# A change to a kernel

A Trainium2 kernel in Tile for eight cores. Each change is traced through the code before it is run; then its result is given, and at the end why.

## The reference

~~~python
import numpy as np
import jax
import jax.numpy as jnp
def _softmax(x, axis=-1):
    return jax.nn.softmax(x, axis=axis)
def _gelu(x):
    return jax.nn.gelu(x, approximate=True)
def _silu(x):
    return jax.nn.silu(x)
def _sigmoid(x):
    return jax.nn.sigmoid(x)
def _layernorm(x, axis=-1, eps=1e-05):
    m = jnp.mean(x, axis=axis, keepdims=True)
    v = jnp.var(x, axis=axis, keepdims=True)
    return (x - m) / jnp.sqrt(v + eps)
def _scatter_add(tgt, idx, src, axis=0):
    return tgt.at[idx].add(src)
def _segment_sum(src, seg, n):
    return jax.ops.segment_sum(src, seg, n)
kernel_name = 'mk_adj_preln_d1_adj_r2_39692c'
def setup_float32(seed: int=0):
    np.random.seed(seed)
    _w = jnp.asarray
    def _rec_inputs():
        import jax
        import jax.numpy as jnp
        _gk = jax.random.key(0)
        x = -0.001547 + 1.001 * jax.random.normal(jax.random.fold_in(_gk, 1), (64, 128, 128), jnp.float32)
        _w = (1.0 + jnp.arange(128, dtype=jnp.float32)) ** (-0.5)
        _w = _w / _w.mean()
        _pij = jnp.clip(0.125 * _w[:, None] * _w[None, :], 0.0, 1.0)
        _a = jax.random.uniform(jax.random.fold_in(_gk, 2), (64, 128, 128)) < _pij
        _a = jnp.logical_or(_a, jnp.swapaxes(_a, -1, -2))
        _a = jnp.logical_or(_a, jnp.eye(128, dtype=bool))
        _af = _a.astype(jnp.float32)
        _af = _af * jax.random.uniform(jax.random.fold_in(_gk, 3), (64, 128, 128), jnp.float32, 0.05, 4.99997)
        adj = _af
        return (x, adj)
    x, adj = _rec_inputs()
    def _L0_gnn_setup():
        import jax, jax.numpy as jnp
        import numpy as np
        B, N, NAB, NF, NG = (8, 128, 128, 128, 64)
        CUTOFF = 5.0
        LN2 = float(np.log(2.0))
        def ssp(x):
            return jax.nn.softplus(x) - LN2
        key = jax.random.key(0)
        ks = jax.random.split(key, 12)
        r = jax.random.normal(ks[0], (B, N, NAB), dtype=jnp.float32)
        e = jax.random.uniform(ks[1], (B, N, N), dtype=jnp.float32) * CUTOFF
        A = (jax.random.uniform(ks[2], (B, N, N)) < 0.3).astype(jnp.float32)
        s = 0.05
        W1 = jax.random.normal(ks[3], (NF, NG), dtype=jnp.float32) * s
        b1 = jnp.zeros((NF,), jnp.float32)
        W2 = jax.random.normal(ks[4], (NF, NF), dtype=jnp.float32) * s
        b2 = jnp.zeros((NF,), jnp.float32)
        Wa = jax.random.normal(ks[5], (NF, NAB), dtype=jnp.float32) * s
        Wd1 = jax.random.normal(ks[6], (NAB, NF), dtype=jnp.float32) * s
        bd1 = jnp.zeros((NAB,), jnp.float32)
        Wd2 = jax.random.normal(ks[7], (NAB, NAB), dtype=jnp.float32) * s
        bd2 = jnp.zeros((NAB,), jnp.float32)
        return {'r': r, 'e': e, 'A': A, 'W1': W1, 'b1': b1, 'W2': W2, 'b2': b2, 'Wa': Wa, 'Wd1': Wd1, 'bd1': bd1, 'Wd2': Wd2, 'bd2': bd2}
    _L0_gnn_all = _L0_gnn_setup()
    _L0_gnn_in = {k: v for k, v in _L0_gnn_all.items() if k in ('W1', 'b1', 'W2', 'b2', 'Wa', 'Wd1', 'bd1', 'Wd2', 'bd2')}
    del _L0_gnn_all
    return {'x': x, 'adj': adj, 'L0_gnn_W1': _L0_gnn_in['W1'], 'L0_gnn_b1': _L0_gnn_in['b1'], 'L0_gnn_W2': _L0_gnn_in['W2'], 'L0_gnn_b2': _L0_gnn_in['b2'], 'L0_gnn_Wa': _L0_gnn_in['Wa'], 'L0_gnn_Wd1': _L0_gnn_in['Wd1'], 'L0_gnn_bd1': _L0_gnn_in['bd1'], 'L0_gnn_Wd2': _L0_gnn_in['Wd2'], 'L0_gnn_bd2': _L0_gnn_in['bd2']}
def reference_float32(x, adj, L0_gnn_W1, L0_gnn_b1, L0_gnn_W2, L0_gnn_b2, L0_gnn_Wa, L0_gnn_Wd1, L0_gnn_bd1, L0_gnn_Wd2, L0_gnn_bd2):
    import jax
    import jax.numpy as jnp
    def _L0_gnn_ref(r, e, A, W1, b1, W2, b2, Wa, Wd1, bd1, Wd2, bd2):
        import jax, jax.numpy as jnp
        import numpy as np
        B, N, NAB, NF, NG = (8, 128, 128, 128, 64)
        CUTOFF = 5.0
        LN2 = float(np.log(2.0))
        def ssp(x):
            return jax.nn.softplus(x) - LN2
        offsets = jnp.linspace(0.0, CUTOFF, NG, dtype=jnp.float32)
        width = offsets[1] - offsets[0]
        coeff = -0.5 / (width * width)
        diff = e[:, :, :, None] - offsets
        g = jnp.exp(coeff * diff * diff)
        h = ssp(jnp.einsum('bijg,fg->bijf', g, W1) + b1)
        Wf = jnp.einsum('bijf,gf->bijg', h, W2) + b2
        rf = jnp.einsum('bjd,fd->bjf', r, Wa)
        Am = A[:, :, :, None]
        Wf = Wf * Am
        y = jnp.einsum('bjf,bijf->bif', rf, Wf * Am)
        y = ssp(jnp.einsum('bif,df->bid', y, Wd1) + bd1)
        y = jnp.einsum('bid,ed->bie', y, Wd2) + bd2
        return y
    h = jnp.maximum(_layernorm(x, axis=-1), 0.0)
    x = x + _L0_gnn_ref(h, adj, adj, L0_gnn_W1, L0_gnn_b1, L0_gnn_W2, L0_gnn_b2, L0_gnn_Wa, L0_gnn_Wd1, L0_gnn_bd1, L0_gnn_Wd2, L0_gnn_bd2)
    return x
_drawn_inputs = setup_float32
def setup_float32(seed=0):
    import zlib
    import numpy as np
    out = dict(_drawn_inputs(seed))
    spreads = {'L0_gnn_b1': (0.0, 0.1),
     'L0_gnn_b2': (0.0, 0.1),
     'L0_gnn_bd1': (0.0, 0.346),
     'L0_gnn_bd2': (0.0, 0.1)}
    factors = {}
    for name, (base, spread) in spreads.items():
        noise = np.random.default_rng([zlib.crc32(name.encode()), seed]).standard_normal(out[name].shape)
        drawn = base * np.exp(spread * noise) if base else spread * noise
        out[name] = jnp.asarray(drawn.astype(out[name].dtype))
    for name, factor in factors.items():
        out[name] = (out[name] * factor).astype(out[name].dtype)
    return out
def setup_inputs():
    return {k: jnp.asarray(v).astype(jnp.bfloat16) for k, v in setup_float32(0).items()}
def reference(**inputs):
    out = reference_float32(**{k: v.astype(jnp.float32) for k, v in inputs.items()})
    return jax.tree.map(lambda v: v.astype(jnp.bfloat16), out)
~~~

## The kernel

This version passes the check below. Parts that the changes do not touch are left out, as marked.

~~~python
import contextlib
import math
import numpy as np
import ml_dtypes
from concourse import mybir
import concourse.bass as bass
AF = mybir.ActivationFunctionType
OP = mybir.AluOpType
BF = mybir.dt.bfloat16
F32 = mybir.dt.float32
I32 = mybir.dt.int32
ET = mybir.EngineType
NB = 8
LN2 = math.log(2.0)
WIDTH = 5.0 / 63.0
GSCALE = math.sqrt(0.5) / WIDTH
MAGIC = 8388608.0
CH = 7
NG = 5
NS = NG * CH
NV = NG * 128
TARGET = 105000
IF_EXTRA = 60000
ZS = (4, (1,))
PHASES = (17,)
HSB = 10
NSBUF = 26
ACT_SQ = ()
class Plan:
    LAT = {"T": 200, "A": 210, "V": 150, "G": 150, "D": 0}
    def __init__(self, rings, target):
        self.ops, self.wr, self.rings, self.target = [], {}, rings, target
        self.users, self.avail = {}, {}
    def arrive(self, tok, t):
        self.avail[tok] = t
    def op(self, engs, fn, rd=(), wr=(), ring=(), mode=None, after=(), extra=0):
        i = len(self.ops)
        deps = {}
        for t in rd:
            for w in self.wr.get(t, ()):
                deps[w] = True
            if t not in self.wr and t not in self.avail:
                raise KeyError(t)
            self.users.setdefault(t, []).append(i)
        for a in after:
            deps.setdefault(a, False)
        for t in wr:
            self.wr.setdefault(t, []).append(i)
            self.users.setdefault(t, []).append(i)
        base = max([self.avail.get(t, 0) for t in rd], default=0)
        for r, t, off in ring:
            if i not in self.users.setdefault(t, []):
                self.users[t].append(i)
        self.ops.append(dict(engs=engs, fn=fn, deps=deps, ring=ring, mode=mode, base=base, extra=extra, i=i))
        return i
    def run(self, ifop):
# ... lines 57 to 76 left out
        def dep_time(i, e):
            t = ops[i]["base"]
            for d, data in ops[i]["deps"].items():
                if not data:
                    t = max(t, start[d])
                elif eng[d] == e:
                    t = max(t, fin[d] + (0 if e == "T" else 110))
                else:
                    t = max(t, fin[d] + self.LAT[eng[d]])
            return t
# ... lines 87 to 102 left out
        while ready:
# ... lines 104 to 136 left out
            else:
                start[i], fin[i], eng[i] = s, s + d, e
                free[e] = s + d
                if e == "A" and ops[i]["mode"]:
                    mode = ops[i]["mode"]
            for r, tok, off in ops[i]["ring"]:
                queue[r].append(tok)
            ready.remove(i)
            for x in succ[i]:
# ... lines 146 to 149 left out
        assert len(order) == n
        order.sort(key=lambda i: (start[i], i))
        self.start, self.fin, self.eng = start, fin, eng
        return order
def input_shard_spec():
    return {
        "x": (("core_a", "core_b", "hbm"), None, None),
        "adj": (("core_a", "core_b", "hbm"), None, None),
    }
def kernel(tc, ins, outs):
# ... lines 160 to 165 left out
    cst_np[:, 0:128] = np.eye(128)
    cst_np[:, 128:256] = (ar[:, None] <= ar[None]) - 256.0 * np.eye(128)
    cst_np[:, 256:384] = ar[:, None] < ar[None]
    cst_np[0, 384:512] = ar
    cst_np[0, 512:768] = -16.0
    ln2_hi = float(np.float32(-LN2).astype(bf))
    cst_np[:, 768:896] = ln2_hi
    cst_np[:, 896:1024] = -LN2 - ln2_hi
    cst_d = nc.inline_tensor(cst_np.astype(bf), name="cst_bf")
    fc_np = np.zeros((128, 8), np.float32)
    fc_np[:, 0:NG] = 16.0 * (7 - 128.0 * np.arange(NG)[None])
    fc_np[:, NG] = -GSCALE * WIDTH * (ar % 64)
    fc_d = nc.inline_tensor(fc_np, name="cst_f32")
    sel_np = np.zeros((128, 2 * CH, 64), np.float32)
    for k in range(2 * CH):
        sel_np[(k // CH) * 8 + k % CH, k, :] = 1.0
    sel_d = nc.inline_tensor(sel_np.reshape(128, 2 * CH * 64).astype(bf), name="cst_sel")
    PARTS = ((0,), (1, 2), (3, 4))
    NSB = NSBUF
    P = Plan({"mm": 2, "z": 3, "y": 1, "key": 6, "gt": 10, "hs": HSB, "o": 6, "zs": 2, "sq": 4, "sq2": 3, "ch": 1, "S": NSB, "r0": 1,
              "rT": 1}, TARGET)
    with (
        tc.sbuf_pool(name="const", bufs=1) as cp,
        tc.sbuf_pool(name="scat", bufs=NSB) as sp,
        tc.sbuf_pool(name="hbuf", bufs=3) as hp,
        tc.psum_pool(name="psA", bufs=2) as psA,
        tc.psum_pool(name="psZ", bufs=3) as psZ,
        tc.psum_pool(name="psY", bufs=1) as psY,
        tc.manual_schedule(engines={ET.PE, ET.Activation, ET.DVE, ET.Pool}),
    ):
        E = {"T": nc.tensor, "A": nc.scalar, "V": nc.vector, "G": nc.gpsimd}
        def copy(e, dst, src):
            (nc.scalar.copy if e == "A" else E[e].tensor_copy)(dst, src)
        warm = cp.tile([128, 1], BF, name="warm")
        nc.vector.memset(warm[:], 0.0)
        ones = cp.tile([128, 128], BF, name="ones")
        nc.vector.memset(ones[:], 1.0)
        adjN = [cp.tile([128, 4, 128], BF, name=f"adjN{gm}") for gm in range(2)]
        cst = cp.tile([128, 384], BF, name="cst")
        cst2 = cp.tile([128, 640], BF, name="cst2")
        fc = cp.tile([128, 8], F32, name="fc")
# ... lines 207 to 209 left out
        nc.sync.dma_start(out=adjN[1][:], in_=adj[4:8].rearrange("b i j -> i b j"))
        nc.scalar.dma_start(out=cst2[:], in_=cst_d[:, 384:1024])
        nc.scalar.activation(warm[:], warm[:], AF.Derivative_Erf)
        xN = cp.tile([128, NB, 128], BF, name="xN")
        nc.sync.dma_start(out=xN[:], in_=x.rearrange("b i j -> i b j"))
        wraw = cp.tile([128, 5, 128], BF, name="wraw")
# ... lines 216 to 219 left out
        sel = cp.tile([128, 2 * CH * 64], BF, name="sel")
        nc.sync.dma_start(out=sel[:], in_=sel_d[:, :])
        bcol = cp.tile([128, 2], BF, name="bcol")
        for n, k in enumerate(("b1", "bd1")):
            nc.sync.dma_start(out=bcol[:, n : n + 1], in_=ins["L0_gnn_" + k].rearrange("(p o) -> p o", o=1))
        brow = cp.tile([1, 2, 128], BF, name="brow")
        for n, k in enumerate(("b2", "bd2")):
            nc.sync.dma_start(out=brow[:, n, :], in_=ins["L0_gnn_" + k].rearrange("(o f) -> o f", o=1))
        xR = cp.tile([128, 2, 512], BF, name="xR")
# ... lines 229 to 231 left out
        )
        for t, v in (("adj0", 2600), ("adj1", 3600), ("cst", 2900), ("fc", 3700), ("xN", 5100), ("cst2", 5600),
                     ("wraw", 6600), ("sel", 8200), ("bcol", 8300), ("brow", 9200), ("xR", 10500)):
            P.arrive(t, v)
        ident = cst[:, 0:128]
        Upm = cst[:, 128:256]
        Ust = cst[:, 256:384]
        rowl = cst2[:, 0:128]
        rowr = cst2[:, 128:384]
        nln2 = (cst2[:, 384:512], cst2[:, 512:640])
        goff = fc[:, 0:NG]
        offb = fc[:, NG : NG + 1]
        iota = cp.tile([128, NV], F32, name="iota")
        X = [cp.tile([128, 4, 256], BF, name=f"X{gm}") for gm in range(2)]
        Pm = [cp.tile([128, NV], BF, name=f"Pm{b}") for b in range(NB)]
        nz = [cp.tile([128, 4, 128], BF, name=f"nz{gm}") for gm in range(2)]
        nch, nm1, nsq, nmid, b16, tot, ovf, sd, vv = (
            cp.tile([128, NB], F32, name=k) for k in ("nch", "nm1", "nsq", "nmid", "b16", "tot", "ovf", "sd", "vv")
        )
        nchb = cp.tile([128, NB], BF, name="nchb")
        rel = cp.tile([128, NB, NG], BF, name="rel")
        novf = cp.tile([128, 1], F32, name="novf")
        keep = cp.tile([128, 1], F32, name="keep")
        novi = cp.tile([128, 1], I32, name="novi")
        st = cp.tile([128, NB, 6], F32, name="st")
        mv = cp.tile([128, NB, 2], F32, name="mv")
        kc = [[cp.tile([128, 4, len(p), 8], F32, name=f"kc{gm}_{n}") for n, p in enumerate(PARTS)] for gm in range(2)]
        Dm = [[cp.tile([128, 4, 128], BF, name=f"Dm{gm}_{g}") for g in range(NG)] for gm in range(2)]
        A2P = [[cp.tile([128, 4, 128], BF, name=f"A2P{gm}_{g}") for g in range(NG)] for gm in range(2)]
        eT = [[cp.tile([128, 4, 128], BF, name=f"eT{gm}_{n}") for n in range(len(PARTS))] for gm in range(2)]
        part_of = {g: (n, p.index(g)) for n, p in enumerate(PARTS) for g in p}
        bc = cp.tile([128, 2], F32, name="bc")
        wT = cp.tile([128, 5, 128], BF, name="wT")
        W1T, W2T, WaT, Wd1T, Wd2T = (wT[:, n, :] for n in range(5))
        brep = cp.tile([128, 2, 128], F32, name="brep")
        xb = cp.tile([128, 2, 4, 128], F32, name="xb")
        iot = xb[:].rearrange("p g k e -> p (g k e)")[:, 0:NV].bitcast(I32)
        rf, rfb, A2T = (
            [cp.tile([128, 4, 128], BF, name=f"{k}{gm}") for gm in range(2)] for k in ("rf", "rfb", "A2T")
        )
        rfP = [[cp.tile([128, 4, 128], BF, name=f"rfP{gm}_{g}") for g in range(NG)] for gm in range(2)]
        yden = cp.tile([128, 2, 512], BF, name="yden")
        every = [cp.tile([128, 8, 512], BF, name="every")] * 2
        mine = [cp.tile([128, 4, 128], BF, name=f"mine{gm}") for gm in range(2)]
        ysb = cp.tile([128, 4, 128], BF, name="ysb")
        sfin = cp.tile([128, 4, 128], BF, name="sfin")
        H = {}
        P.op({"G": 606}, lambda e: nc.gpsimd.iota(iot, pattern=[[1, NV]], base=0, channel_multiplier=0), wr=["iot"])
        P.op({"G": 656, "V": 400}, lambda e: E[e].tensor_copy(iota[:], iot), rd=["iot"], wr=["iota"])
        for gm in range(2):
            for n in range(len(PARTS)):
                P.op({"G": 455}, lambda e, gm=gm, n=n: nc.gpsimd.memset(eT[gm][n][:], 0.0), wr=[f"eT0{gm}{n}"])
        P.op({"G": 125}, lambda e: nc.gpsimd.tensor_copy(bc[:], bcol[:]), rd=["bcol"], wr=["bc"])
        P.op({"G": 881}, lambda e: nc.gpsimd.memset(yden[:], 0.0), wr=["yden"])
        def startup(gm):
            bs = slice(4 * gm, 4 * gm + 4)
            def t_nz(e):
                nc.vector.tensor_scalar(nz[gm][:], adjN[gm][:], 0.0, None, OP.not_equal)
            P.op({"V": 202}, t_nz, [f"adj{gm}"], [f"nz{gm}"])
            def t_dg(e):
                H["dg", gm] = psZ.tile([128, 4], F32, name="dg", tag="z")
                for b4 in range(4):
                    nc.tensor.matmul(
                        H["dg", gm][:, b4 : b4 + 1], nz[gm][:, b4, :], ones[:, 0:1], start=True, stop=True
                    )
            P.op({"T": 110}, t_dg, [f"nz{gm}"], [("dg", gm)], [("z", ("dg", gm), 0)])
            def t_nch(e):
                nc.vector.tensor_scalar(nch[:, bs], H["dg", gm][:], float(CH // 2), 1.0 / CH, OP.add, OP.mult)
                nc.vector.tensor_scalar(nch[:, bs], nch[:, bs], MAGIC, None, OP.add)
                nc.vector.tensor_scalar(nchb[:, bs], nch[:, bs], MAGIC, None, OP.subtract)
            P.op({"V": 470}, t_nch, [("dg", gm)], [f"nchb{gm}"])
            def t_dc(e):
                H["dc", gm] = psA.tile([128, 4, 128], F32, name="dc", tag="mm")
                for b4 in range(4):
                    nc.tensor.matmul(H["dc", gm][:, b4, :], nz[gm][:, b4, :], Upm, start=True, stop=True)
            P.op({"T": 430}, t_dc, [f"nz{gm}", "cst"], [("dc", gm)], [("mm", ("dc", gm), 0)])
            def t_aT(e):
                H["aT", gm] = psA.tile([128, 4, 128], BF, name="aT", tag="mm")
                for b4 in range(4):
                    nc.tensor.transpose(H["aT", gm][:, b4, :], adjN[gm][:, b4, :], ident)
            P.op({"T": 430}, t_aT, [f"adj{gm}", "cst"], [("aT", gm)], [("mm", ("aT", gm), 0)])
            def t_ch(e):
                H["ch", gm] = cp.tile([128, 4, 128], F32, name="ch")
                nc.scalar.activation(H["ch", gm][:], H["dc", gm][:], AF.Copy, bias=MAGIC + 52.0, scale=1.0 / CH)
            P.op({"A": 478}, t_ch, [("dc", gm)], [("ch", gm)], [("ch", ("ch", gm), 0)])
            def t_X0(e):
                copy(e, X[gm][:, :, 0:128], H["aT", gm][:])
            P.op({"A": 478, "V": 331}, t_X0, [("aT", gm)], [f"Xe{gm}"])
            def t_A2T(e):
                if e == "A":
                    nc.scalar.activation(A2T[gm][:], H["aT", gm][:], AF.Square)
                else:
                    E[e].tensor_tensor(A2T[gm][:], X[gm][:, :, 0:128], X[gm][:, :, 0:128], OP.mult)
            P.op({"V": 335, "G": 1107}, t_A2T, [f"Xe{gm}"], [f"A2T{gm}"])
            def t_bps(e):
                t = H["bps", gm] = psZ.tile([128, 2, 4], F32, name="bps", tag="z")
                nc.tensor.matmul(t[:, 0, :], Ust, nchb[:, bs], start=True, stop=True)
                nc.tensor.matmul(t[:, 1, :], ones[:], nchb[:, bs], start=True, stop=True)
            P.op({"T": 60}, t_bps, [f"nchb{gm}", "cst"], [("bps", gm)], [("z", ("bps", gm), 0)])
            def t_n1(e):
                nc.vector.tensor_scalar(nm1[:, bs], nchb[:, bs], -1.0, None, OP.add)
                nc.vector.tensor_tensor(nsq[:, bs], nchb[:, bs], nchb[:, bs], OP.mult)
            P.op({"V": 150}, t_n1, [f"nchb{gm}"], [f"nm1{gm}"])
            def t_mid(e):
                t = H["bps", gm]
                nc.vector.scalar_tensor_tensor(nmid[:, bs], t[:, 0, :], -2.0, nm1[:, bs], OP.mult, OP.subtract)
            P.op({"V": 75}, t_mid, [("bps", gm), f"nm1{gm}"], [f"nmid{gm}"])
            def t_b16(e):
                nc.vector.tensor_scalar(b16[:, bs], H["bps", gm][:, 0, :], 16.0, None, OP.mult)
                nc.vector.tensor_copy(tot[:, bs], H["bps", gm][:, 1, :])
            P.op({"V": 140}, t_b16, [("bps", gm)], [f"b16{gm}"])
            def t_rel(e):
                nc.vector.tensor_tensor(
                    rel[:, bs, :], b16[:, bs].unsqueeze(2).to_broadcast([128, 4, NG]),
                    goff.unsqueeze(1).to_broadcast([128, 4, NG]), OP.add,
                )
            P.op({"V": 85}, t_rel, [f"b16{gm}", "fc"], [f"rel{gm}"])
            def t_ord1(e):
                nc.vector.tensor_scalar(H["ch", gm][:], H["ch", gm][:], MAGIC, 9.0, OP.subtract, OP.mult)
            P.op({"V": 335}, t_ord1, [("ch", gm)], [("ch9", gm)])
            def t_ord2(e):
                nc.vector.tensor_tensor(X[gm][:, :, 128:256], H["ch", gm][:], H["dc", gm][:], OP.add)
            P.op({"V": 602}, t_ord2, [("ch9", gm), ("ch", gm), ("dc", gm)], [f"Xw{gm}"])
            for lo, hi, da, dv in ((0, 128, 293, 163), (128, NV, 613, 263)):
                for b in range(4 * gm, 4 * gm + 4):
                    def t_sq(e, b=b, lo=lo, hi=hi):
                        t = H["sq", b, lo] = cp.tile([128, hi - lo], BF, name=f"sq{min(lo, 1)}", bufs=3 if lo else 4)
                        nc.scalar.activation(t[:], iota[:, lo:hi], AF.Square, bias=nmid[:, b : b + 1], scale=2.0)
                    rg = "sq" if lo == 0 else "sq2"
                    P.op({"A": da}, t_sq, ["iota", f"nmid{gm}"], [("sq", b, lo)], [(rg, ("sq", b, lo), 0)])
                    def t_hot(e, b=b, lo=lo, hi=hi):
                        nc.vector.tensor_scalar(
                            Pm[b][:, lo:hi], H["sq", b, lo][:], nsq[:, b : b + 1], None, OP.is_lt
                        )
                    P.op({"V": dv}, t_hot, [("sq", b, lo), f"nm1{gm}"], [f"Pm{b}{lo}"])
        startup(0)
        startup(1)
        def t_ovf(e):
            nc.vector.tensor_scalar(ovf[:], tot[:], NV + 0.5, None, OP.is_gt, OP.add, accum_out=novf[:])
            nc.vector.tensor_scalar(keep[:], novf[:], 0.5, None, OP.is_lt)
            nc.vector.tensor_copy(novi[:], novf[:])
        P.op({"V": 460}, t_ovf, ["b160", "b161"], ["ovf"])
        for b in range(NB):
            P.op({"V": 202}, lambda e, b=b: nc.vector.bn_stats(st[:, b, :], xN[:, b, :]), ["xN"], [f"st{b}"])
            P.op({"V": 75}, lambda e, b=b: nc.vector.bn_aggr(mv[:, b, :], st[:, b, :]), [f"st{b}"], [f"mv{b}"])
        half = cp.tile([128, NB], F32, name="half")
        P.op({"G": 50}, lambda e: nc.gpsimd.memset(half[:], -0.5), wr=["half"])
        P.op({"V": 73}, lambda e: nc.vector.tensor_scalar(vv[:], mv[:, :, 1], 1e-5, None, OP.add),
             [f"mv{b}" for b in range(NB)], ["vv"])
        P.op({"G": 1619}, lambda e: nc.gpsimd.tensor_tensor(sd[:], vv[:], half[:], OP.pow), ["vv", "half"], ["sd"])
        def t_w(e):
            H["wps"] = psZ.tile([128, 5, 128], BF, name="wps", tag="z")
            for n in range(5):
                nc.tensor.transpose(H["wps"][:, n, :], wraw[:, n, :], ident)
        P.op({"T": 330}, t_w, ["wraw", "cst"], ["wps"], [("z", "wps", 0)])
        def t_w1(e):
            nc.scalar.activation(wT[:, 0, :], H["wps"][:, 0, :], AF.Copy, scale=math.sqrt(math.pi) / 2.0)
        P.op({"A": 158}, t_w1, ["wps"], ["W1"])
        P.op({"A": 478, "V": 331}, lambda e: copy(e, wT[:, 1:5, :], H["wps"][:, 1:5, :]), ["wps"], ["W"])
        def t_bpp(e):
            bpp = H["bpp"] = psZ.tile([128, 2, 128], F32, name="bpp", tag="z")
            for n, wt in enumerate((W2T, Wd2T)):
                nc.tensor.matmul(bpp[:, n, :], nln2[0], wt, start=True, stop=False)
                nc.tensor.matmul(bpp[:, n, :], nln2[1], wt, start=False, stop=False)
                nc.tensor.matmul(bpp[:, n, :], ones[0:1, :], brow[0:1, n, :], start=False, stop=True)
        P.op({"T": 600}, t_bpp, ["W", "brow", "cst2"], ["bpp"], [("z", "bpp", 0)])
        P.op({"A": 264, "V": 331}, lambda e: copy(e, brep[:], H["bpp"][:]), ["bpp"], ["brep"])
        for gm in range(2):
            bs = slice(4 * gm, 4 * gm + 4)
            def t_norm(e, gm=gm):
                t = H["r0", gm] = cp.tile([128, 4, 128], BF, name="r0", bufs=1)
                for b4 in range(4):
                    b = 4 * gm + b4
                    nc.vector.tensor_scalar(
                        t[:, b4, :], xN[:, b, :], mv[:, b, 0:1], sd[:, b : b + 1], OP.subtract, OP.mult
                    )
            P.op({"V": 410}, t_norm, ["xN", "sd"] + [f"mv{b}" for b in range(NB)], [("r0", gm)], [("r0", ("r0", gm), 0)])
            def t_rT(e, gm=gm):
                t = H["ptx", gm] = psZ.tile([128, 4, 128], BF, name="ptx", tag="z")
                for b4 in range(4):
                    nc.tensor.transpose(t[:, b4, :], H["r0", gm][:, b4, :], ident)
            P.op({"T": 264}, t_rT, [("r0", gm)], [("ptx", gm)], [("z", ("ptx", gm), 0)])
            def t_relu(e, gm=gm):
                t = H["rT", gm] = cp.tile([128, 4, 128], BF, name="rT", bufs=1)
                if e == "A":
                    nc.scalar.activation(t[:], H["ptx", gm][:], AF.Relu)
                else:
                    nc.vector.tensor_scalar(t[:], H["ptx", gm][:], 0.0, None, OP.max)
            P.op({"A": 478, "V": 331}, t_relu, [("ptx", gm)], [("rT", gm)], [("rT", ("rT", gm), 0)])
            def t_prf(e, gm=gm):
                t = H["prf", gm] = psZ.tile([128, 4, 128], F32, name="prf", tag="z")
                for b4 in range(4):
                    nc.tensor.matmul(t[:, b4, :], H["rT", gm][:, b4, :], WaT, start=True, stop=True)
            P.op({"T": 264}, t_prf, [("rT", gm), "W"], [("prf", gm)], [("z", ("prf", gm), 0)])
            P.op({"A": 478, "V": 598}, lambda e, gm=gm: copy(e, rf[gm][:], H["prf", gm][:]), [("prf", gm)], [f"rf{gm}"])
            def t_rfb(e, gm=gm):
                E[e].tensor_tensor(
                    rfb[gm][:], rf[gm][:], brep[:, 0, :].unsqueeze(1).to_broadcast([128, 4, 128]), OP.mult
                )
            P.op({"V": 602, "G": 1107}, t_rfb, [f"rf{gm}", "brep"], [f"rfb{gm}"])
            def t_xb(e, gm=gm):
                E[e].tensor_tensor(
                    xb[:, gm], xR[:, gm].rearrange("p (k e) -> p k e", k=4),
                    brep[:, 1, :].unsqueeze(1).to_broadcast([128, 4, 128]), OP.add,
                )
            P.op({"V": 602, "G": 1107}, t_xb, ["xR", "brep"], [f"xb{gm}"])
        def dense(gm, yd, pd, z):
            gd, hd = (mine[k][:].rearrange("p k e -> p (k e)") for k in range(2))
            od = ysb
            with tc.For_i(0, 128) as pp:
# ... lines 442 to 446 left out
                nc.tensor.matmul(pd[:, 1, :], W1T[0:64, :], gd[0:64, :], start=True, stop=True)
                nc.scalar.activation(hd, pd[:, 1, :], AF.Softplus, bias=bc[:, 0:1])
                for b4 in range(4):
                    nc.tensor.matmul(z[:, b4, :], hd[:, 128 * b4 : 128 * b4 + 128], W2T, start=True, stop=True)
                nc.vector.tensor_tensor(od[:], z[:], rf[gm][:], OP.mult)
                for b4 in range(4):
                    nc.tensor.matmul(yd[:, b4, i], od[:, b4, :], A2T[gm][:, b4, i], start=True, stop=True)
# ... lines 454 to 456 left out
            nc.vector.tensor_copy(yv, z[:])
            nc.vector.tensor_tensor(yv, yd[:], yv, OP.add)
        def t_if(e):
            flag = nc.values_load(novi[0:1, 0:1], min_val=0, max_val=NB)
            with tc.If(flag > 0):
                yd = psY.tile([128, 4, 128], F32, name="yd", tag="y")
                pd = psA.tile([128, 2, 512], F32, name="pd", tag="mm")
                z = psZ.tile([128, 4, 128], F32, name="zd", tag="z")
                for gm in range(2):
                    dense(gm, yd, pd, z)
        def gather(gm, g):
            n, gi = part_of[g]
            lo = 0 if g == 0 else 128
            for bp in range(2):
                bs = slice(2 * bp, 2 * bp + 2)
                key, pg = ("key", gm, g, bp), ("pg", gm, g, bp)
                def views(t):
                    return t[:].rearrange("p b i -> p (b i)").bitcast(BF).rearrange("p (b i t) -> p b i t", b=2, t=2)
                def t_pg(e, bp=bp, pg=pg):
                    t = H[pg] = psZ.tile([128, 2, 2, 128], F32, name="pg", tag="z")
                    pm = [Pm[4 * gm + 2 * bp + bb][:, 128 * g : 128 * g + 128] for bb in range(2)]
                    for bb in range(2):
                        nc.tensor.matmul(
                            t[:, :, bb, :], pm[bb], X[gm][:, 2 * bp + bb, :].rearrange("p (k i) -> p k i", k=2),
                            start=bb == 0, stop=False,
                        )
                    for bb in range(2):
                        b = 4 * gm + 2 * bp + bb
                        nc.tensor.matmul(
                            t[:, 1, bb, :], pm[bb], rel[:, b, g : g + 1].to_broadcast([128, 128]),
                            start=False, stop=False,
                        )
                    nc.tensor.matmul(t[:, 1], rowl, rowr, start=False, stop=True)
                b0 = 4 * gm + 2 * bp
                P.op({"T": 600}, t_pg, [f"Xe{gm}", f"Xw{gm}", f"rel{gm}", "cst2", f"Pm{b0}{lo}", f"Pm{b0 + 1}{lo}"],
                     [pg], [("z", pg, 0)])
                def t_key(e, key=key, pg=pg):
                    t = H[key] = cp.tile([128, 2, 128], F32, name="key", bufs=6)
                    nc.vector.tensor_scalar(
                        t[:].bitcast(I32), H[pg][:, 1].bitcast(I32), -2147483648, None, OP.bitwise_or
                    )
                P.op({"V": 331}, t_key, [pg], [("k0", key)], [("key", key, 0)])
                def t_low(e, key=key, pg=pg):
                    copy(e, views(H[key])[:, :, :, 0], H[pg][:, 0])
                P.op({"A": 264}, t_low, [("k0", key), pg], [key])
                def t_sq(e, key=key, pg=pg, bs=bs):
                    kv = views(H[key])
                    if e == "A":
                        nc.scalar.activation(A2P[gm][g][:, bs, :], H[pg][:, 0], AF.Square)
                    else:
                        E[e].tensor_tensor(A2P[gm][g][:, bs, :], kv[:, :, :, 0], kv[:, :, :, 0], OP.mult)
                if (gm, g, bp) in ACT_SQ:
                    P.op({"A": 264}, t_sq, [pg], [f"A2P{gm}{g}"])
                else:
                    P.op({"V": 331, "G": 681}, t_sq, [key], [f"A2P{gm}{g}"])
                for bb in range(2):
                    def t_max(e, key=key, bp=bp, bb=bb):
                        nc.vector.max(kc[gm][n][:, 2 * bp + bb, gi, :], H[key][:, bb, :])
                    P.op({"V": 202}, t_max, [key], [f"kc{gm}{n}"])
                def t_dm(e, key=key, bs=bs):
                    copy(e, Dm[gm][g][:, bs, :], views(H[key])[:, :, :, 1])
                P.op({"V": 331, "G": 336, "A": 264}, t_dm, [key], [f"Dm{gm}{g}"])
        def etrans(gm, n):
            m = 8 * len(PARTS[n])
            def t_pt(e):
                t = H["pt", gm, n] = psZ.tile([m, 4, 128], BF, name="pt", tag="z")
                for b4 in range(4):
                    ev = kc[gm][n][:, b4].rearrange("p g s -> p (g s)").bitcast(BF)
                    nc.tensor.transpose(t[:, b4, :], ev.rearrange("p (s t) -> p s t", t=2)[:, :, 0], ident)
            P.op({"T": 264}, t_pt, [f"kc{gm}{n}"], [("pt", gm, n)], [("z", ("pt", gm, n), 0)])
            P.op({"A": 478, "V": 331}, lambda e: copy(e, eT[gm][n][0:m], H["pt", gm, n][:]),
                 [("pt", gm, n), f"eT0{gm}{n}"], [f"eT{gm}{n}"])
        def gather_rf(gm, g):
            lo = 0 if g == 0 else 128
            def t_pf(e):
                t = H["pf", gm, g] = psZ.tile([128, 4, 128], F32, name="pf", tag="z")
                for b4 in range(4):
                    nc.tensor.matmul(
                        t[:, b4, :], Pm[4 * gm + b4][:, 128 * g : 128 * g + 128], rf[gm][:, b4, :],
                        start=True, stop=True,
                    )
            P.op({"T": 264}, t_pf, [f"rf{gm}"] + [f"Pm{4 * gm + b4}{lo}" for b4 in range(4)], [("pf", gm, g)],
                 [("z", ("pf", gm, g), 0)])
            P.op({"A": 478, "V": 598}, lambda e: copy(e, rfP[gm][g][:], H["pf", gm, g][:]), [("pf", gm, g)],
                 [f"rfP{gm}{g}"])
        for gm in range(2):
            for n, p in enumerate(PARTS):
                for g in p:
# ... lines 545 to 548 left out
        def part_units(gm):
            u = []
            for n, p in enumerate(PARTS):
                u += [((gm, n, s), (gm, n, s + 1)) for s in range(0, len(p) * CH - 1, 2)]
            return u
        cross = [((0, 0, CH - 1), (1, 0, CH - 1))]
        u1 = part_units(1)
        units = part_units(0) + cross + u1
        NU = len(units)
        def slot_of(t):
            gm, n, s = t
            return gm, PARTS[n][s // CH], s % CH
        last = {}
        def chain(kind, i):
            a = [last[kind]] if kind in last else []
            last[kind] = i
            return a
        def unit_group(us, phase):
            key = ("gt", us[0])
            def t_pa(e):
                t = H["pa", us[0]] = psA.tile([128, 2, 512], F32, name="pa", tag="mm")
                for d, u in enumerate(us):
                    (ga, na, sa), (gb, nb, sb) = units[u]
                    if ga == gb:
# ... lines 573 to 575 left out
                        )
                    else:
                        for h, (gg, nn, ss) in enumerate(units[u]):
                            nc.tensor.matmul(
# ... lines 580 to 587 left out
            def t_g(e):
                t = H[key] = cp.tile([128, 2, 512], BF, name="gt", bufs=10)
                nc.scalar.activation(
                    t[:, 0 : len(us), :], H["pa", us[0]][:, 0 : len(us), :], AF.Derivative_Erf, bias=offb, scale=GSCALE
                )
            return P.op({"A": 144 + 427 * len(us)}, t_g, [("pa", us[0]), "fc"], [key], [("gt", key, 0)],
                        mode="erf", after=phase)
        def expand(us, phase):
            gk = ("gt", us[0])
            def t_ph(e):
                for u in us:
                    H["ph", u] = psA.tile([128, 2, 512], F32, name="ph", tag="mm")
                for d, u in enumerate(us):
                    for h in range(2):
                        sl = slice(64 * h, 64 * h + 64)
                        nc.tensor.matmul(H["ph", u][:, h, :], W1T[sl, :], H[gk][sl, d, :], start=True, stop=True)
# ... lines 604 to 607 left out
            for u in us:
                def t_sp(e, u=u):
                    H["hs", u] = hp.tile([128, 2, 512], BF, name="hs", bufs=HSB)
                    nc.scalar.activation(H["hs", u][:], H["ph", u][:], AF.Softplus, bias=bc[:, 0:1])
# ... lines 612 to 614 left out
        def slot(u, h):
# ... lines 616 to 618 left out
            def t_eq(e):
                H["S", t] = sp.tile([128, 4, 128], BF, name="S")
                nc.vector.tensor_scalar(H["S", t][:], Dm[gm][g][:], -1.0 - s, None, OP.is_equal)
# ... lines 622 to 624 left out
            def t_mul(e):
                E[e].tensor_tensor(H["S", t][:], H["S", t][:], A2P[gm][g][:], OP.mult)
            P.op({"V": 335, "G": 1107}, t_mul, [("eq", t), f"A2P{gm}{g}"], [("S", t)])
            def t_z(e):
                H[zt] = psZ.tile([128, 4, 128], F32, name="z", tag="z")
                for b4 in range(4):
                    nc.tensor.matmul(
                        H[zt][:, b4, :], H["hs", u][:, h, 128 * b4 : 128 * b4 + 128], W2T, start=True, stop=True
                    )
            i = P.op({"T": 264}, t_z, [("hs", u), "W", f"rfP{gm}{g}"], [zt], [("z", zt, 0)], after=[last["z"]] if "z" in last else [])
            last["z"] = i
            oc = [last["o"]] if "o" in last else []
            if (2 * u + h) % ZS[0] in ZS[1]:
                def t_zs(e):
                    H["zs", t] = hp.tile([128, 4, 128], BF, name="zs", bufs=2)
                    nc.scalar.copy(H["zs", t][:], H[zt][:])
                P.op({"A": 478}, t_zs, [zt], [("zs", t)], [("zs", ("zs", t), 0)])
                def t_o(e):
                    H[ot] = hp.tile([128, 4, 128], BF, name="o", bufs=6)
                    nc.vector.tensor_tensor(H[ot][:], H["zs", t][:], rfP[gm][g][:], OP.mult)
                P.op({"V": 335}, t_o, [("zs", t), f"rfP{gm}{g}"], [ot], [("o", ot, 0)], after=oc)
            else:
                def t_o(e):
                    H[ot] = hp.tile([128, 4, 128], BF, name="o", bufs=6)
                    nc.vector.tensor_tensor(H[ot][:], H[zt][:], rfP[gm][g][:], OP.mult)
                P.op({"V": 602}, t_o, [zt, f"rfP{gm}{g}"], [ot], [("o", ot, 0)], after=oc)
            last["o"] = len(P.ops) - 1
            def t_y(e):
                if ("y", gm) not in H:
                    y = H["y", gm] = psY.tile([128, 4, 128], F32, name="yps", tag="y")
                    for b4 in range(4):
                        nc.tensor.matmul(y[:, b4, :], rfb[gm][:, b4, :], A2T[gm][:, b4, :], start=b4 == 0, stop=False)
                    H["cnt", gm] = 0
                H["cnt", gm] += 1
                for b4 in range(4):
                    nc.tensor.matmul(
                        H["y", gm][:, b4, :], H[ot][:, b4, :], H["S", t][:, b4, :],
                        start=False, stop=H["cnt", gm] == NS and b4 == 3,
                    )
            first = gm not in ycount
            ycount[gm] = ycount.get(gm, 0) + 1
            i = P.op({"T": 528 if first else 264}, t_y, [ot, ("S", t)] + ([f"rfb{gm}", f"A2T{gm}"] + [("ysb", 0)] * gm if first else []),
                     [("y", gm)], [("y", ("y", gm), 0)] if first else [],
                     after=[last[("y", gm)]] if ("y", gm) in last else [])
            last[("y", gm)] = i
        ycount = {}
        def finish(gm):
            def t_ysb(e):
                nc.vector.scalar_tensor_tensor(
                    ysb[:], H["y", gm][:], keep[:], yden[:, gm, :].rearrange("p (b i) -> p b i", b=4),
                    OP.mult, OP.add,
                )
            P.op({"V": 663}, t_ysb, [("y", gm), "IF"], [("ysb", gm)])
            def t_y1(e):
                H["y1", gm] = psZ.tile([128, 4, 128], F32, name="y1", tag="z")
                nc.tensor.matmul(H["y1", gm][:], Wd1T, ysb[:], start=True, stop=True)
            P.op({"T": 262}, t_y1, [("ysb", gm)], [("y1", gm)], [("z", ("y1", gm), 0)])
            def t_s(e):
                nc.scalar.activation(sfin[:], H["y1", gm][:], AF.Softplus, bias=bc[:, 1:2])
            P.op({"A": 571}, t_s, [("y1", gm), "bc"], [("s", gm)], mode="sp", after=erfs[-1])
            def t_y2(e):
                y2 = H["y2", gm] = psZ.tile([128, 4, 128], F32, name="y2", tag="z")
                sv = sfin[:].rearrange("p b (i k) -> p b i k", k=4)
                for k in range(4):
                    for b4 in range(4):
                        nc.tensor.matmul(
                            y2[32 * b4 : 32 * b4 + 32, k, :], sv[:, b4, :, k], Wd2T,
                            start=True, stop=True, tile_position=(0, 32 * b4),
                        )
            P.op({"T": 500}, t_y2, [("s", gm)], [("y2", gm)], [("z", ("y2", gm), 0)])
            def t_mine(e):
                nc.vector.tensor_tensor(mine[gm][:], H["y2", gm][:], xb[:, gm], OP.add)
            P.op({"V": 602}, t_mine, [("y2", gm), f"xb{gm}"], [("mine", gm)])
            def t_send(e):
                with tc.collective(replica_groups=[list(range(8))], shared_outs=[every[gm][:]], sems=1) as cc:
                    (recv,) = cc.sems
                    cc.remote_dma_broadcast_einops(
                        every[gm][:], mine[gm][:].rearrange("p k e -> p (k e)"), remote_sem=recv,
                        repeat="R p f -> S p R f",
                    )
                    cc.wait_inc(recv, 16, acquire=[every[gm][:]])
                nc.sync.dma_start(
                    out=out.rearrange("(r g b) (i k) e -> g (b i) r (k e)", r=8, g=2, k=4)[gm], in_=every[gm][:]
                )
            P.op({"G": 1500}, t_send, [("mine", gm)], [("sent", gm)], extra=(18000, 9000)[gm])
        rds = ["ovf", "W", "W1", "bc", "fc", "yden", "adj0", "adj1"]
        rds += [f"{k}{gm}" for k in ("rf", "rfb", "A2T") for gm in range(2)]
        ifop = P.op({"T": 0}, t_if, rds, ["IF"], [("mm", "IFm", 0), ("z", "IFz", 0), ("y", "IFy", 0)], extra=IF_EXTRA)
        erfs, sps = [], []
        lo = 0
        for np_, cut in enumerate(PHASES + (NU,)):
            prev = sps[-1] if sps else []
            pairs = [list(range(a, min(a + 2, cut))) for a in range(lo, cut, 2)]
            erfs.append([unit_group(us, prev) for us in pairs])
            sps.append([i for us in pairs for i in expand(us, erfs[-1])])
            lo = cut
        for u in range(NU):
            for h, t in enumerate(units[u]):
# ... lines 723 to 730 left out
~~~

## The check

Each version is built for the chip and then run in the instruction-level simulator with its race detector on. The run must end, and the outputs must be finite and agree with the reference within bounds. A version can fail by a data race, a semaphore race, a deadlock, NaN or inf, wrong values, a read of memory that it has not written, or a refusal by the build. The simulator fills memory that was never written with NaN and refuses most reads of bytes that still belong to an earlier tile. Tile gives a tile its slot at its first write; tiles of one tag take their slots in the order in which the code first writes them, while other ready work may be reordered; a deadlock over slots is found when the kernel is built. The race detector takes semaphore waits and drains, with what follows from them, as order. Queue order serves between TensorE's matmuls and transposes, except in the row-tile case below; on another engine it does not order a compute instruction's write after an earlier compute instruction's read, whatever the distance. It also counts as data races, when nothing orders them, two engines on one PSUM bank and 32-partition quadrant, reads included; two matmuls from different row tiles of one tiling mode into one bank and quadrant; and two Pool instructions in which different Q7 cores both read or both write the same 16 partitions, the cores being counted from each operand's start partition. A wait on an engine's compute instruction covers its earlier compute instructions. Most reads of SBUF or PSUM bytes last written under another tensor's name are refused, padding included.

## Change 1, to the kernel above

~~~diff
--- before.py
+++ after.py
@@ -182,7 +182,7 @@
     sel_d = nc.inline_tensor(sel_np.reshape(128, 2 * CH * 64).astype(bf), name="cst_sel")
     PARTS = ((0,), (1, 2), (3, 4))
     NSB = NSBUF
-    P = Plan({"mm": 2, "z": 3, "y": 1, "key": 6, "gt": 10, "hs": HSB, "o": 6, "zs": 2, "sq": 4, "sq2": 3, "ch": 1, "S": NSB, "r0": 1,
+    P = Plan({"mm": 2, "z": 3, "y": 1, "key": 6, "gt": 10, "hs": HSB, "o": 6, "zs": 2, "sq": 2, "sq2": 2, "ch": 1, "S": NSB, "r0": 1,
               "rT": 1}, TARGET)
     with (
         tc.sbuf_pool(name="const", bufs=1) as cp,
@@ -243,10 +243,11 @@
         offb = fc[:, NG : NG + 1]
         iota = cp.tile([128, NV], F32, name="iota")
         X = [cp.tile([128, 4, 256], BF, name=f"X{gm}") for gm in range(2)]
-        Pm = [cp.tile([128, NV], BF, name=f"Pm{b}") for b in range(NB)]
+        PmP = [[cp.tile([128, 2, NV], BF, name=f"Pm{gm}_{bp}") for bp in range(2)] for gm in range(2)]
+        Pm = [PmP[b // 4][b % 4 // 2][:, b % 2, :] for b in range(NB)]
         nz = [cp.tile([128, 4, 128], BF, name=f"nz{gm}") for gm in range(2)]
-        nch, nm1, nsq, nmid, b16, tot, ovf, sd, vv = (
-            cp.tile([128, NB], F32, name=k) for k in ("nch", "nm1", "nsq", "nmid", "b16", "tot", "ovf", "sd", "vv")
+        nch, nm1, rn2, nmid, b16, tot, ovf, sd, vv = (
+            cp.tile([128, NB], F32, name=k) for k in ("nch", "nm1", "rn2", "nmid", "b16", "tot", "ovf", "sd", "vv")
         )
         nchb = cp.tile([128, NB], BF, name="nchb")
         rel = cp.tile([128, NB, NG], BF, name="rel")
@@ -295,11 +296,14 @@
                         H["dg", gm][:, b4 : b4 + 1], nz[gm][:, b4, :], ones[:, 0:1], start=True, stop=True
                     )
             P.op({"T": 110}, t_dg, [f"nz{gm}"], [("dg", gm)], [("z", ("dg", gm), 0)])
-            def t_nch(e):
-                nc.vector.tensor_scalar(nch[:, bs], H["dg", gm][:], float(CH // 2), 1.0 / CH, OP.add, OP.mult)
-                nc.vector.tensor_scalar(nch[:, bs], nch[:, bs], MAGIC, None, OP.add)
-                nc.vector.tensor_scalar(nchb[:, bs], nch[:, bs], MAGIC, None, OP.subtract)
-            P.op({"V": 470}, t_nch, [("dg", gm)], [f"nchb{gm}"])
+            def tiny(fn, rd, wr, d=73):
+                P.op({"V": d}, lambda e: fn(), rd, wr)
+            tiny(lambda: nc.vector.tensor_scalar(
+                nch[:, bs], H["dg", gm][:], float(CH // 2), 1.0 / CH, OP.add, OP.mult), [("dg", gm)], [f"nch1{gm}"])
+            tiny(lambda: nc.vector.tensor_scalar(nch[:, bs], nch[:, bs], MAGIC, None, OP.add),
+                 [f"nch1{gm}"], [f"nch2{gm}"])
+            tiny(lambda: nc.vector.tensor_scalar(nchb[:, bs], nch[:, bs], MAGIC, None, OP.subtract),
+                 [f"nch2{gm}"], [f"nchb{gm}"])
             def t_dc(e):
                 H["dc", gm] = psA.tile([128, 4, 128], F32, name="dc", tag="mm")
                 for b4 in range(4):
@@ -328,18 +332,18 @@
                 nc.tensor.matmul(t[:, 0, :], Ust, nchb[:, bs], start=True, stop=True)
                 nc.tensor.matmul(t[:, 1, :], ones[:], nchb[:, bs], start=True, stop=True)
             P.op({"T": 60}, t_bps, [f"nchb{gm}", "cst"], [("bps", gm)], [("z", ("bps", gm), 0)])
-            def t_n1(e):
-                nc.vector.tensor_scalar(nm1[:, bs], nchb[:, bs], -1.0, None, OP.add)
-                nc.vector.tensor_tensor(nsq[:, bs], nchb[:, bs], nchb[:, bs], OP.mult)
-            P.op({"V": 150}, t_n1, [f"nchb{gm}"], [f"nm1{gm}"])
+            tiny(lambda: nc.vector.tensor_scalar(nm1[:, bs], nchb[:, bs], -1.0, 0.5, OP.add, OP.mult), [f"nchb{gm}"], [f"nm1{gm}"])
+            tiny(lambda: nc.vector.tensor_scalar(rn2[:, bs], nchb[:, bs], 0.5, 0.5, OP.mult, OP.max), [f"nchb{gm}"], [f"rn{gm}"])
+            tiny(lambda: nc.vector.reciprocal(rn2[:, bs], rn2[:, bs]), [f"rn{gm}"], [f"rn2{gm}"], 130)
             def t_mid(e):
                 t = H["bps", gm]
-                nc.vector.scalar_tensor_tensor(nmid[:, bs], t[:, 0, :], -2.0, nm1[:, bs], OP.mult, OP.subtract)
-            P.op({"V": 75}, t_mid, [("bps", gm), f"nm1{gm}"], [f"nmid{gm}"])
-            def t_b16(e):
-                nc.vector.tensor_scalar(b16[:, bs], H["bps", gm][:, 0, :], 16.0, None, OP.mult)
-                nc.vector.tensor_copy(tot[:, bs], H["bps", gm][:, 1, :])
-            P.op({"V": 140}, t_b16, [("bps", gm)], [f"b16{gm}"])
+                nc.vector.scalar_tensor_tensor(nmid[:, bs], t[:, 0, :], -1.0, nm1[:, bs], OP.mult, OP.subtract)
+            P.op({"V": 75}, t_mid, [("bps", gm), f"nm1{gm}"], [f"mid{gm}"])
+            tiny(lambda: nc.vector.tensor_tensor(nmid[:, bs], nmid[:, bs], rn2[:, bs], OP.mult),
+                 [f"mid{gm}", f"rn2{gm}"], [f"nmid{gm}"])
+            tiny(lambda: nc.vector.tensor_scalar(b16[:, bs], H["bps", gm][:, 0, :], 16.0, None, OP.mult),
+                 [("bps", gm)], [f"b16{gm}"])
+            tiny(lambda: nc.vector.tensor_copy(tot[:, bs], H["bps", gm][:, 1, :]), [("bps", gm)], [f"tot{gm}"])
             def t_rel(e):
                 nc.vector.tensor_tensor(
                     rel[:, bs, :], b16[:, bs].unsqueeze(2).to_broadcast([128, 4, NG]),
@@ -352,25 +356,34 @@
             def t_ord2(e):
                 nc.vector.tensor_tensor(X[gm][:, :, 128:256], H["ch", gm][:], H["dc", gm][:], OP.add)
             P.op({"V": 602}, t_ord2, [("ch9", gm), ("ch", gm), ("dc", gm)], [f"Xw{gm}"])
-            for lo, hi, da, dv in ((0, 128, 293, 163), (128, NV, 613, 263)):
-                for b in range(4 * gm, 4 * gm + 4):
-                    def t_sq(e, b=b, lo=lo, hi=hi):
-                        t = H["sq", b, lo] = cp.tile([128, hi - lo], BF, name=f"sq{min(lo, 1)}", bufs=3 if lo else 4)
-                        nc.scalar.activation(t[:], iota[:, lo:hi], AF.Square, bias=nmid[:, b : b + 1], scale=2.0)
-                    rg = "sq" if lo == 0 else "sq2"
-                    P.op({"A": da}, t_sq, ["iota", f"nmid{gm}"], [("sq", b, lo)], [(rg, ("sq", b, lo), 0)])
-                    def t_hot(e, b=b, lo=lo, hi=hi):
+            for lo, hi, da, dv in ((0, 128, 293, 136), (128, NV, 613, 336)):
+                for bp in range(2):
+                    for bb in range(2):
+                        def t_sq(e, bp=bp, bb=bb, lo=lo, hi=hi):
+                            b = 4 * gm + 2 * bp + bb
+                            if bb == 0:
+                                H["sq", gm, bp, lo] = cp.tile(
+                                    [128, 2, hi - lo], BF, name=f"sq{min(lo, 1)}", bufs=2
+                                )
+                            nc.scalar.activation(
+                                H["sq", gm, bp, lo][:, bb, :], iota[:, lo:hi], AF.Square,
+                                bias=nmid[:, b : b + 1], scale=rn2[:, b : b + 1],
+                            )
+                        rg = "sq" if lo == 0 else "sq2"
+                        tok = ("sq", gm, bp, lo)
+                        P.op({"A": da}, t_sq, ["iota", f"nmid{gm}", f"rn2{gm}"] + [(tok, 0)] * bb, [tok, (tok, bb)],
+                             [(rg, tok, 0)] if bb == 0 else [])
+                    def t_hot(e, bp=bp, lo=lo, hi=hi):
                         nc.vector.tensor_scalar(
-                            Pm[b][:, lo:hi], H["sq", b, lo][:], nsq[:, b : b + 1], None, OP.is_lt
+                            PmP[gm][bp][:, :, lo:hi], H["sq", gm, bp, lo][:], 1.0, None, OP.is_lt
                         )
-                    P.op({"V": dv}, t_hot, [("sq", b, lo), f"nm1{gm}"], [f"Pm{b}{lo}"])
+                    P.op({"V": dv}, t_hot, [("sq", gm, bp, lo)], [f"Pm{gm}{bp}{lo}"])
         startup(0)
         startup(1)
-        def t_ovf(e):
-            nc.vector.tensor_scalar(ovf[:], tot[:], NV + 0.5, None, OP.is_gt, OP.add, accum_out=novf[:])
-            nc.vector.tensor_scalar(keep[:], novf[:], 0.5, None, OP.is_lt)
-            nc.vector.tensor_copy(novi[:], novf[:])
-        P.op({"V": 460}, t_ovf, ["b160", "b161"], ["ovf"])
+        P.op({"V": 73}, lambda e: nc.vector.tensor_scalar(
+            ovf[:], tot[:], NV + 0.5, None, OP.is_gt, OP.add, accum_out=novf[:]), ["tot0", "tot1"], ["novf"])
+        P.op({"V": 69}, lambda e: nc.vector.tensor_scalar(keep[:], novf[:], 0.5, None, OP.is_lt), ["novf"], ["keep"])
+        P.op({"V": 69}, lambda e: nc.vector.tensor_copy(novi[:], novf[:]), ["novf"], ["ovf"])
         for b in range(NB):
             P.op({"V": 202}, lambda e, b=b: nc.vector.bn_stats(st[:, b, :], xN[:, b, :]), ["xN"], [f"st{b}"])
             P.op({"V": 75}, lambda e, b=b: nc.vector.bn_aggr(mv[:, b, :], st[:, b, :]), [f"st{b}"], [f"mv{b}"])
@@ -487,8 +500,7 @@
                             start=False, stop=False,
                         )
                     nc.tensor.matmul(t[:, 1], rowl, rowr, start=False, stop=True)
-                b0 = 4 * gm + 2 * bp
-                P.op({"T": 600}, t_pg, [f"Xe{gm}", f"Xw{gm}", f"rel{gm}", "cst2", f"Pm{b0}{lo}", f"Pm{b0 + 1}{lo}"],
+                P.op({"T": 600}, t_pg, [f"Xe{gm}", f"Xw{gm}", f"rel{gm}", "cst2", f"Pm{gm}{bp}{lo}"],
                      [pg], [("z", pg, 0)])
                 def t_key(e, key=key, pg=pg):
                     t = H[key] = cp.tile([128, 2, 128], F32, name="key", bufs=6)
@@ -535,7 +547,7 @@
                         t[:, b4, :], Pm[4 * gm + b4][:, 128 * g : 128 * g + 128], rf[gm][:, b4, :],
                         start=True, stop=True,
                     )
-            P.op({"T": 264}, t_pf, [f"rf{gm}"] + [f"Pm{4 * gm + b4}{lo}" for b4 in range(4)], [("pf", gm, g)],
+            P.op({"T": 264}, t_pf, [f"rf{gm}", f"Pm{gm}0{lo}", f"Pm{gm}1{lo}"], [("pf", gm, g)],
                  [("z", ("pf", gm, g), 0)])
             P.op({"A": 478, "V": 598}, lambda e: copy(e, rfP[gm][g][:], H["pf", gm, g][:]), [("pf", gm, g)],
                  [f"rfP{gm}{g}"])
@@ -674,7 +686,7 @@
                     ysb[:], H["y", gm][:], keep[:], yden[:, gm, :].rearrange("p (b i) -> p b i", b=4),
                     OP.mult, OP.add,
                 )
-            P.op({"V": 663}, t_ysb, [("y", gm), "IF"], [("ysb", gm)])
+            P.op({"V": 663}, t_ysb, [("y", gm), "IF", "keep"], [("ysb", gm)])
             def t_y1(e):
                 H["y1", gm] = psZ.tile([128, 4, 128], F32, name="y1", tag="z")
                 nc.tensor.matmul(H["y1", gm][:], Wd1T, ysb[:], start=True, stop=True)
~~~

### Trace

1. Hunks in order.
- Plan rings: "sq" 4→2 and "sq2" 3→2.
- `Pm` becomes slices of four `PmP` tiles [128, 2, 640] BF. `nsq` is replaced by `rn2`, still F32 [128, 8].
- `t_nch` is split into three `tiny` ops on `nch`/`nchb`, reading PSUM tile `dg`.
- `t_n1` and `t_b16` are split; `rn2` is computed with a reciprocal; `nmid` is rescaled; a `tot{gm}` token appears.
- The `sq` tiles become pairs with `bufs=2`; `t_hot` writes a pair of batches at once with threshold 1.0.
- `t_ovf` is split into three ops with tokens "novf", "keep", "ovf".
- `t_pg` and `t_pf` wait on the new `Pm` tokens; `t_ysb` adds "keep".

2. Split of `t_nch`. Could the closures bind late, or the steps be reordered? `tiny` wraps `fn` passed per call, and `bs` and `gm` are locals of `startup(gm)`, so gm=0 keeps slice 0:4 and gm=1 keeps 4:8. The tokens chain `dg` → `nch1` → `nch2` → `nchb`, so each in-place write of `nch[:, bs]` is emitted after its producer. Only the first step reads PSUM `dg`, and it lists `("dg", gm)`, so the z ring counts it as a user. Tile makes the waits between the three Vector ops from their accesses. Closed by `[f"nch1{gm}"], [f"nch2{gm}"]`.

3. Can the new token names collide? `nch1{gm}` gives nch10, nch11; `rn{gm}` gives rn0, rn1; `rn2{gm}` gives rn20, rn21; `mid{gm}` gives mid0, mid1. `Pm{gm}{bp}{lo}` gives Pm000, Pm00128, Pm010, Pm01128, Pm100 and so on. All are distinct.

4. Does the arithmetic still select the same slots? Before: (2v − 2·base − (n−1))² < n². Now `nm1` = (n−1)·0.5, `rn2` = 1/max(n/2, 0.5), and the mid step gives −base − (n−1)/2, then times `rn2`. The activation computes ((v − base − (n−1)/2)·2/n)², compared with 1.
- n=1: scale 2, bias −2·base; v=base gives 0 (selected), v=base±1 gives 4 (not).
- n=3: v=base gives (2/3)² = 0.444; v=base−1 gives (4/3)² = 1.78.
- n=19, the largest (128 nonzeros, (128+3)/7 rounds to 19): the inside edge gives (18/19)² ≈ 0.898, the outside edge (20/19)² ≈ 1.108.
- n=0: `max` keeps the reciprocal finite at 2, and 2v − 2·base + 1 is an odd integer, whose square is at least 1, so nothing is selected.

5. The squares are stored in BF. Does rounding cross 1.0? The bf16 spacing just under 1 is about 0.004, while the nearest edges lie about 0.1 away. The cancellation of v·rn2 against nmid has fp32 terms of at most about 1280 for n=1, with errors near 1e-4, and for n=1 powers of two make it exact. For n=19 the terms are near 67. The Trainium skill's ScalarE page describes scale and bias as one fp32 fused multiply-add, so no extra narrow rounding enters before the square. The one-hot matrix is unchanged.

6. Are the new operands legal? `scale=rn2[:, b : b + 1]` is a [128, 1] fp32 SBUF pointer; the same ScalarE page allows per-partition pointers for scale as well as bias. `reciprocal` is a Vector op, in place on [128, 4] F32, one element read for the same element written. `tensor_scalar(rn2, nchb, 0.5, 0.5, mult, max)` uses two immediates. `tot` is read from PSUM by Vector only, one PSUM input. Nothing is refused here.

7. Are `rn2` and `nmid` written before use? `t_sq` reads `nmid{gm}` and `rn2{gm}`. The second token is written by the reciprocal, which reads `rn{gm}`, so the pre-reciprocal value cannot be scaled in by order. `nmid{gm}` is now written only by the multiply, which needs `mid{gm}` and `rn2{gm}`. All columns are covered: gm=0 writes 0:4, gm=1 writes 4:8.

8. Pair tiles `sq`. First trip gm=0, lo=0, bp=0, bb=0: a tile [128, 2, 128] under tag sq0 is made and half 0 written. bb=1: it reads `(tok, 0)`, which the bb=0 op registered, so the H entry exists; it writes half 1. `t_hot` reads `tok`, whose writer list holds both ops, so both halves are written before the read. Middle: gm=0, bp=1 takes the second slot. Then gm=1, bp=0 is the third tile and needs the first slot. Last: gm=1, bp=1 with lo=128, a tile [128, 2, 512] under sq1.

9. Could two slots deadlock? The third tile's ring entry waits on the users of pair (0, 0): two squares and one `t_hot`, since `tok` is in `wr` of both and in `rd` of the hot op. None of those depends on a later pair. The bb=1 op takes no ring entry and so cannot block on one. `bufs=2` equals the rings "sq": 2 and "sq2": 2. Ring_time and part of run are left out, so their exact timing is not judged; the counts handed to them agree with the pool. No cycle shows.

10. Do `PmP` shapes and readers agree? `PmP[gm][bp][:, :, lo:hi]` is [128, 2, 128] or [128, 2, 512], matching the sq tile. Batch b=5 maps to `PmP[1][0][:, 1, :]`; writer gm=1, bp=0, bb=1 gives b = 4+0+1 = 5. b=7 maps to `PmP[1][1][:, 1, :]`, likewise. Readers slice `Pm[b][:, 128g:128g+128]`, a [128, 128] access with unit step. `t_pg` for bp reads batches 4gm+2bp and the next, both under `Pm{gm}{bp}{lo}`; `t_pf` reads all four and lists both pairs. g=0 uses lo=0, and g=1..4 lie in 128:640. Every read column has its token.

11. Overlap of the wide write with an earlier matmul: the lo=128 write touches 128:640 of each half, g=0 matmuls read 0:128. Even were the strided ranges taken as overlapping, the resulting dependency would follow emission order, which adds a wait, not a cycle.

12. `bps` split. Its readers are `t_mid`, the b16 op and the tot op; all list `("bps", gm)`, so the z slot is held for each. All are on Vector, so no second engine reads that bank. `rel` still waits on `b16{gm}`.

13. `t_ovf` split. The accumulating op needs tot0 and tot1, so all eight columns exist. `keep` and `novi` read "novf". The conditional lists "ovf", now written by the `novi` copy, so its register load has its writer ahead. `t_ysb` reads `keep[:]`, no longer covered by "ovf"; the added "keep" token covers it.

14. Space: sq0 stays 1024 bytes (4×256 against 2×512), sq1 goes from 3×1024 to 2×2048, and Pm stays 10240. Growth is 1 KiB, small. No printed line still names `nsq`.

15. Weighing. No fault follows from any step. The riskiest new access is `t_hot` reading a two-writer `sq` tile in a two-slot ring; it is closed by `[tok, (tok, bb)]` on both squares and the read of `tok`. The next risk is the normalised comparison, closed by the 0.898/1.108 margin at n=19. The forecast is that the version passes, with residual doubt in the scheduler lines left out.

Verdict before the run: it passes the check (chance of passing: 88 in 100).

### Result

The version passed the check.

## Why change 1 passed

A near version gave wrong values:

~~~text
AssertionError: relative error 2.848992e+00 > 2e-2
assert 2.8489917983440542 < 0.02
~~~

From that version to this one:

~~~diff
--- before.py
+++ after.py
@@ -333,10 +333,10 @@
                 nc.tensor.matmul(t[:, 1, :], ones[:], nchb[:, bs], start=True, stop=True)
             P.op({"T": 60}, t_bps, [f"nchb{gm}", "cst"], [("bps", gm)], [("z", ("bps", gm), 0)])
-            tiny(lambda: nc.vector.tensor_scalar(nm1[:, bs], nchb[:, bs], -1.0, None, OP.add), [f"nchb{gm}"], [f"nm1{gm}"])
+            tiny(lambda: nc.vector.tensor_scalar(nm1[:, bs], nchb[:, bs], -1.0, 0.5, OP.add, OP.mult), [f"nchb{gm}"], [f"nm1{gm}"])
             tiny(lambda: nc.vector.tensor_scalar(rn2[:, bs], nchb[:, bs], 0.5, 0.5, OP.mult, OP.max), [f"nchb{gm}"], [f"rn{gm}"])
             tiny(lambda: nc.vector.reciprocal(rn2[:, bs], rn2[:, bs]), [f"rn{gm}"], [f"rn2{gm}"], 130)
             def t_mid(e):
                 t = H["bps", gm]
-                nc.vector.scalar_tensor_tensor(nmid[:, bs], t[:, 0, :], -2.0, nm1[:, bs], OP.mult, OP.subtract)
+                nc.vector.scalar_tensor_tensor(nmid[:, bs], t[:, 0, :], -1.0, nm1[:, bs], OP.mult, OP.subtract)
             P.op({"V": 75}, t_mid, [("bps", gm), f"nm1{gm}"], [f"mid{gm}"])
             tiny(lambda: nc.vector.tensor_tensor(nmid[:, bs], nmid[:, bs], rn2[:, bs], OP.mult),
~~~

The riskiest place is the rescaled one-hot test. `t_sq` applies `scale=rn2`, which is 2/n for n ≥ 1, to `iota`, and `nmid` is also multiplied by `rn2`. So what `t_mid` leaves in `nmid` must be the negated, unscaled centre, −base − (n−1)/2. The line with `-1.0, nm1[:, bs], OP.mult, OP.subtract`, together with `-1.0, 0.5, OP.add, OP.mult` for `nm1`, gives exactly that. The square is then (2(v − base − (n−1)/2)/n)², below 1 for v = base to base+n−1 and nowhere else.

The near version kept `-2.0` and n−1, right for the earlier `scale=2.0` against `nsq`, but also multiplied by 2/n. It computed (2(v − 2·base − (n−1))/n)², a window of the right width about twice the right centre. With base 10 and n = 3 it selected 21 to 23, not 10 to 12. `Pm` was therefore misplaced, while `tot`, and with it `keep` and `flag`, did not notice. The message, relative error 2.848992e+00 and finite, fits. The rule is the affine form func(scale·in + bias), from the ScalarE skill page, with the code's own factors.

The trace in hindsight. The forecast was right. Step 4 decided it, recomputing the centre and both edges; step 5 added the margin against bf16 rounding. Recounted: 18/19 squared is 0.898 and 20/19 squared 1.108; for n = 3 the values are 0.444 and 1.78; sq1 grows from 3072 to 4096 bytes. Steps 8 and 9 rested partly on the left-out `run` and ring_time lines; the pass settles for this build that two slots per `sq` tag neither deadlock nor get read early. It does not settle timing on a chip, not run.

To carry over. When a comparison is normalised by moving a factor into an activation's scale, recompute the bias in the same units and test the first and last selected index with a non-zero base: a factor of 2 kept from the old form moves the window.
